# A change to a kernel

A Trainium2 kernel in Tile for eight cores. Each change is traced through the code before it is run; then its result is given, and at the end why.

## The inputs

From the reference program:

~~~python
kernel_name = 'mk_cond_resid_d2_seqx_r2_dbef81'
~~~

The reference program's inputs, by name, type and shape, before any split over the cores:

~~~text
x: bfloat16 [8, 512, 1024]
cond_2048: bfloat16 [8, 1024]
L0_cond_Wq: bfloat16 [16, 512, 32]
L0_cond_Wk: bfloat16 [16, 512, 32]
L0_cond_Wv: bfloat16 [16, 512, 32]
L0_cond_Wo: bfloat16 [512, 512]
L1_cond_coupling: bfloat16 [1024, 1024]
L1_cond_bias: bfloat16 [1024]
~~~

## The kernel

This version passes the check below.

~~~python
from contextlib import ExitStack
import numpy as np
import concourse.bass as bass
from concourse import mybir
from concourse.masks import make_identity
F32 = mybir.dt.float32
F16 = mybir.dt.float16
BF = mybir.dt.bfloat16
ALU = mybir.AluOpType
ACTF = mybir.ActivationFunctionType
AX = mybir.AxisListType
P = 128
H = 0.01
EPS = 0.08
AL = 0.7
BE = 0.8
NB = 8
WC = 32
WF = 64
T_STEPS = 512
NF = T_STEPS // WF
ORDER = [
    0, 1, 2, 4, 3, 12, 26, 8, 5, 27, 13, 14, 62, 6, 16, 9, 15, 7, 63, 28, 17, 10, 64, 29, 30, 31, 18, 32, 34, 19,
    11, 33, 20, 35, 21, 36, 22, 38, 23, 37, 24, 39, 25, 47, 43, 113, 44, 40, 114, 49, 41, 50, 115, 48, 42, 116,
    119, 45, 118, 51, 117, 120, 46, 52, 53, 65, 54, 122, 121, 55, 123, 56, 57, 125, 124, 58, 61, 126, 68, 59, 66,
    70, 69, 134, 71, 127, 60, 148, 136, 130, 135, 149, 137, 128, 131, 73, 138, 72, 74, 151, 67, 184, 139, 132, 75,
    129, 77, 153, 76, 150, 78, 133, 185, 154, 79, 186, 140, 155, 80, 152, 156, 141, 81, 142, 157, 82, 143, 83,
    158, 144, 160, 145, 159, 84, 146, 161, 147, 85, 169, 165, 236, 166, 86, 237, 88, 170, 87, 238, 242, 239, 89,
    162, 173, 171, 241, 163, 172, 243, 167, 174, 240, 90, 168, 164, 91, 187, 92, 93, 102, 175, 95, 176, 245, 94,
    244, 177, 246, 178, 96, 179, 248, 180, 99, 183, 190, 181, 247, 188, 249, 192, 97, 191, 257, 193, 98, 182, 271,
    253, 258, 250, 272, 254, 259, 261, 260, 251, 255, 194, 196, 273, 262, 274, 100, 189, 308, 197, 199, 101, 198,
    103, 252, 277, 200, 309, 104, 256, 201, 276, 275, 105, 310, 278, 203, 202, 263, 204, 106, 279, 264, 265, 280,
    107, 205, 266, 108, 206, 281, 195, 207, 282, 283, 208, 268, 109, 284, 269, 210, 270, 209, 360, 292, 288, 211,
    361, 285, 110, 289, 286, 362, 363, 293, 111, 212, 294, 366, 365, 287, 213, 296, 367, 297, 295, 214, 290, 215,
    298, 291, 224, 299, 217, 300, 369, 216, 368, 311, 301, 370, 364, 302, 267, 218, 303, 372, 304, 112, 221, 307,
    314, 305, 371, 312, 373, 316, 219, 315, 381, 317, 220, 306, 395, 377, 382, 374, 396, 378, 383, 385, 384, 375,
    379, 318, 320, 397, 386, 398, 222, 313, 432, 321, 323, 223, 322, 225, 376, 401, 324, 433, 226, 380, 325, 400,
    399, 227, 434, 402, 327, 326, 228, 387, 328, 229, 403, 388, 389, 404, 230, 329, 390, 231, 330, 405, 319, 331,
    406, 407, 332, 392, 232, 408, 393, 334, 394, 333, 484, 416, 412, 335, 485, 409, 233, 413, 410, 486, 487, 417,
    234, 336, 418, 490, 489, 411, 337, 420, 491, 421, 419, 338, 414, 339, 422, 415, 348, 423, 341, 424, 493, 340,
    492, 435, 425, 494, 488, 426, 391, 342, 427, 496, 428, 235, 345, 431, 438, 429, 495, 436, 497, 440, 343, 439,
    505, 441, 344, 430, 519, 501, 506, 498, 520, 502, 507, 509, 508, 499, 503, 442, 444, 521, 510, 522, 346, 437,
    556, 445, 447, 347, 446, 349, 500, 525, 448, 557, 350, 504, 449, 524, 523, 351, 558, 526, 451, 450, 352, 511,
    452, 353, 527, 512, 513, 528, 354, 453, 514, 355, 454, 529, 443, 530, 455, 532, 531, 456, 516, 356, 517, 458,
    608, 457, 518, 609, 540, 459, 533, 536, 611, 537, 357, 613, 610, 534, 541, 460, 542, 614, 358, 535, 461, 544,
    615, 545, 543, 462, 538, 463, 546, 539, 472, 547, 465, 548, 617, 464, 616, 559, 549, 618, 612, 550, 515, 466,
    551, 620, 552, 469, 555, 562, 553, 619, 359, 560, 621, 564, 467, 563, 629, 565, 468, 554, 643, 625, 630, 622,
    644, 626, 631, 633, 632, 623, 627, 566, 568, 645, 634, 646, 470, 561, 680, 569, 571, 471, 570, 473, 624, 649,
    572, 681, 474, 628, 573, 648, 647, 475, 682, 650, 575, 574, 476, 635, 576, 477, 651, 636, 637, 652, 478, 577,
    638, 479, 578, 653, 567, 654, 579, 656, 655, 580, 640, 480, 641, 582, 730, 581, 642, 731, 664, 583, 657, 660,
    733, 661, 481, 735, 732, 658, 665, 584, 666, 736, 482, 659, 585, 668, 737, 669, 667, 586, 662, 587, 670, 663,
    596, 671, 589, 672, 739, 588, 738, 683, 673, 740, 734, 674, 639, 590, 675, 742, 676, 593, 679, 686, 677, 741,
    483, 684, 743, 688, 591, 687, 751, 689, 592, 678, 765, 747, 752, 744, 766, 748, 753, 755, 754, 745, 749, 690,
    692, 767, 756, 768, 594, 685, 802, 693, 695, 595, 694, 597, 746, 771, 696, 803, 598, 750, 697, 770, 769, 599,
    804, 772, 699, 698, 600, 757, 700, 601, 773, 758, 759, 774, 602, 701, 760, 603, 702, 775, 691, 776, 703, 778,
    777, 704, 762, 604, 763, 706, 852, 705, 764, 853, 786, 707, 779, 782, 855, 783, 605, 857, 854, 780, 787, 708,
    788, 858, 606, 781, 709, 790, 859, 791, 789, 710, 784, 711, 792, 785, 720, 793, 713, 794, 861, 712, 860, 805,
    795, 862, 856, 796, 761, 714, 797, 864, 798, 717, 801, 808, 799, 863, 607, 806, 865, 810, 715, 809, 873, 811,
    716, 800, 948, 869, 874, 866, 949, 870, 875, 877, 876, 867, 871, 812, 814, 950, 878, 951, 718, 807, 721, 815,
    817, 868, 719, 816, 954, 818, 952, 722, 819, 872, 953, 821, 723, 820, 955, 879, 822, 887, 956, 880, 957, 724,
    881, 725, 958, 813, 823, 882, 824, 960, 959, 726, 883, 884, 825, 885, 890, 961, 888, 894, 891, 826, 886, 895,
    889, 898, 969, 827, 899, 828, 965, 970, 892, 966, 973, 900, 962, 829, 727, 974, 830, 963, 967, 893, 728, 831,
    968, 971, 896, 832, 842, 901, 833, 902, 839, 905, 903, 906, 984, 834, 907, 972, 835, 909, 836, 910, 837, 729,
    904, 838, 840, 908, 841, 911, 843, 912, 964, 844, 916, 913, 845, 914, 917, 918, 915, 975, 847, 976, 846, 919,
    977, 897, 978, 920, 848, 980, 921, 983, 981, 849, 922, 982, 923, 850, 924, 927, 925, 928, 938, 931, 926, 929,
    932, 930, 933, 935, 934, 936, 939, 937, 940, 851, 941, 943, 979, 942, 985, 944, 987, 991, 989, 986, 988, 992,
    994, 995, 945, 996, 990, 997, 946, 993, 998, 999, 1002, 1000, 1003, 1001, 1004, 1006, 1007, 1005, 947, 1008,
    1009, 1010, 1013, 1011, 1014, 1017, 1012, 1015, 1018, 1016, 1019, 1020, 1021, 1024, 1022, 1025, 1035, 1028,
    1023, 1026, 1029, 1027, 1030, 1032, 1031, 1033, 1036, 1034, 1037, 1044, 1038, 1039, 1045, 1040, 1041, 1046,
    1042, 1043, 1047, 1048, 1049,
]
def input_shard_spec():
    ax = ("core_a", "core_b", "hbm")
    return {"x": (ax, None, None), "cond_2048": (ax, None)}
def p_coeffs():
    def step(q, k1, k2, k3, p):
        l1 = EPS * (q - BE * p)
        l2 = EPS * (q + H / 2 * k1 - BE * (p + H / 2 * l1))
        l3 = EPS * (q + H / 2 * k2 - BE * (p + H / 2 * l2))
        l4 = EPS * (q + H * k3 - BE * (p + H * l3))
        return p + H / 6 * (l1 + 2 * l2 + 2 * l3 + l4)
    eye = np.eye(5)
    return [step(*eye[i]) for i in range(5)]
def kernel(tc, ins, outs):
    nc = tc.nc
    x, cond, out = ins["x"], ins["cond_2048"], outs[0]
    wq, wk, wv, wo = (ins["L0_cond_W" + c] for c in "qkvo")
    coup, bias = ins["L1_cond_coupling"], ins["L1_cond_bias"]
    CA, _, _, _, RHO = p_coeffs()
    SP = (1 + RHO) * (CA / 2) / 100.0
    V, A, G, PE, SY = nc.vector, nc.scalar, nc.gpsimd, nc.tensor, nc.sync
    def mm(o, l, r, start=False, stop=False):
        PE.matmul(o, l, r, start=start, stop=stop, skip_group_check=True)
    def flat(t):
        return t.rearrange("p b w -> p (b w)")
    with ExitStack() as ctx:
        cp = ctx.enter_context(tc.sbuf_pool(name="const", bufs=1))
        xs = cp.tile([P, 4, 1024], BF, name="xs")
        wqkv = cp.tile([P, 4, 3, 32], BF, name="wqkv")
        wos = cp.tile([P, 4, 512], BF, name="wos")
        mrow = cp.tile([64, 1024], BF, name="mrow")
        mb = cp.tile([P, NB], BF, name="mb")
        bb = cp.tile([P, NB], BF, name="bb")
        ct = cp.tile([P, NB, 1024], BF, name="ct")
        for e in range(4):
            (SY if e % 2 else A).dma_start(xs[:, e, :], x[0, e * P : (e + 1) * P, :])
            if e == 1:
                SY.dma_start(mrow[0:33, :], cond[0:1, :].to_broadcast([33, 1024]))
        for j, w_ in enumerate((wq, wk, wv)):
            (SY if j else A).dma_start(wqkv[:, :, j, :], w_[1].rearrange("(e p) d -> p e d", p=P))
        with nc.allow_non_contiguous_dma("small column loads"):
            SY.dma_start(mb[:], cond[0, :].rearrange("(b p) -> p b", p=P))
            SY.dma_start(bb[:], bias[:].rearrange("(b p) -> p b", p=P))
        A.dma_start(wos[:], wo[:, :].rearrange("(b p) t -> p b t", p=P))
        for b in range(NB):
            SY.dma_start_transpose(out=ct[:, :, b * P : (b + 1) * P], in_=coup[b * P : (b + 1) * P, :])
        i32 = cp.tile([P, P], F32, name="i32")
        def ident(name, scale, dt, eng=None):
            t = cp.tile([P, P], dt, name=name)
            (eng or G).tensor_scalar(t[:], i32[:], float(scale), None, ALU.mult)
            return t
        kap = H * EPS * BE
        hbias = cp.tile([P, 1], F32, name="hbias")
        mcol = cp.tile([P, NB, 1], F32, name="mcol")
        bcol = cp.tile([P, NB, 1], F32, name="bcol")
        c0 = cp.tile([P, NB, 1], F32, name="c0")
        hT = cp.tile([P, 1024], F16, name="hT")
        ws = cp.tile([P, 512], F16, name="ws")
        stat = cp.tile([P, 2 * (NF + 1)], F32, name="stat")
        ones = cp.tile([P, WC], F32, name="ones")
        verdict = cp.tile([1, 1], mybir.dt.int32, name="verdict")
        work = ctx.enter_context(ExitStack())
        sm = work.enter_context(tc.sbuf_pool(name="sm", bufs=1))
        sp = work.enter_context(tc.sbuf_pool(name="st", bufs=1))
        W2 = WC + 2
        tiles, spec, keys = {}, {}, {}
        ops = []
        def decl(tag, shape, dt, pool=sm, bufs=2, zero=None):
            fixed = None
            if zero is not None:
                fixed = []
                for i in range(bufs):
                    t = sp.tile(shape, dt, name=f"{tag}_{i}")
                    G.memset(t[:], zero)
                    fixed.append(t)
            spec[tag] = (shape, dt, pool, bufs, fixed)
        def T(tag, i):
            k = (tag, i)
            if k not in tiles:
                shape, dt, pool, bufs, fixed = spec[tag]
                tiles[k] = fixed[i % bufs] if fixed else pool.tile(shape, dt, name=tag, bufs=bufs)
            return tiles[k]
        rt = sp.tile([P, NB, W2], F32, name="rt")
        G.memset(rt[:], float(RHO))
        G.memset(rt[:, :, 0:2], 0.0)
        CS = [P, NB, WC]
        FS = [P, NB, WF]
        SM = [P, NB, 1]
        W1 = WC + 1
        decl("a2", [P, NB, W1], F32, zero=0.0)
        decl("b2", [P, NB, W1], F32)
        decl("Q2", [P, NB, W1], F32)
        decl("a0", [P, NB, W2], F32, zero=0.0)
        decl("b0", [P, NB, W2], F32, zero=0.0)
        decl("af", [P, NB, WF + 1], F32, zero=0.0)
        for tag in ("G16", "sq0", "ue", "uc", "mu", "ee0", "Tm", "sq", "m_", "rm", "c16", "x0", "tA"):
            decl(tag, CS, F16)
        for tag in ("t",):
            decl(tag, CS, F16)
        decl("T33", [P, NB, WC + 1], F16)
        for tag in ("Q0", "PA"):
            decl(tag, [P, NB, W2], F32)
        decl("g", CS, F32)
        for tag in ("pin", "dG", "ee", "dq", "co", "qc"):
            decl(tag, SM, F32, bufs=4)
        decl("e16", SM, F16)
        for tag in ("q16", "r16", "rh", "v", "am", "k0", "k1", "k2", "k3"):
            decl(tag, FS, F16, bufs=3 if tag in ("q16", "r16", "rh") else 2)
        for tag in ("Tf", "sqf", "mf", "qs"):
            decl(tag, FS, F16, bufs=3)
        for tag in ("qh", "q4b"):
            decl(tag, FS, F16)
        decl("x1", FS, F32, bufs=4)
        decl("uu", FS, F32, bufs=3)
        decl("qF", [P, NB, WF + 1], F32, bufs=2)
        decl("yb", FS, BF)
        decl("mine", [WF, 1026], BF)
        decl("every", [WF, 8, 1026], BF)
        decl("okc", [P, 2], F32, bufs=1)
        decl("okm", [P, 2 * (NF + 1)], F32, bufs=1)
        HS = [P, NB, WC]
        decl("afh", [P, NB, WC + 1], F32, zero=0.0)
        decl("qFh", [P, NB, WC + 1], F32)
        for tag in ("rh", "v", "am", "k0", "k1", "k2", "k3", "qh", "q4b", "Tf", "sqf", "mf", "qs"):
            decl(tag + "h", HS, F16)
        decl("ybh", HS, BF)
        LIM = 15.0**4 / 9
        DSC = float(np.sqrt(LIM / (NB * WF * 1e-2**2)))
        SQS = float(np.sqrt(2.0 / 3.0 / 1e6))
        TH = [1 - CA / 2, 1 - CA / 2 - H * EPS / 2, 1 - CA / 2 - H * EPS / 2, 1 - CA / 2 - H * EPS]
        LA = slice(W2 - 1, W2)
        def bc(ap_, n):
            return ap_.to_broadcast([P, NB, n])
        def start_state():
            V.tensor_scalar(T("pin", -1)[:], mcol[:], (1 - CA / 2) / SP, -AL / BE / SP, ALU.mult, ALU.add)
            ee = T("ee", 0)
            V.scalar_tensor_tensor(ee[:], T("pin", -1)[:], -SP, c0[:], ALU.mult, ALU.add)
            V.tensor_tensor(ee[:], ee[:], bcol[:], ALU.add)
            G.tensor_scalar(T("b0", 0)[:, :, 1:2], mcol[:], 100.0, None, ALU.mult)
            G.tensor_scalar(T("b2", 0)[:, :, 0:1], mcol[:], 100.0, None, ALU.mult)
            g0 = sm.tile(SM, F32, name="g0")
            sq0 = sm.tile(SM, F32, name="sq00")
            V.tensor_tensor(sq0[:], mcol[:], mcol[:], ALU.mult)
            V.tensor_tensor(g0[:], sq0[:], mcol[:], ALU.mult)
            V.scalar_tensor_tensor(ee[:], g0[:], 2.0 / 3.0, ee[:], ALU.mult, ALU.add)
            V.tensor_scalar(sq0[:], sq0[:], -H, 1.0 + H, ALU.mult, ALU.add)
            G.tensor_copy(T("a0", 0)[:, :, 2:W2], bc(sq0[:], WC))
            G.tensor_copy(T("ue", 0)[:], bc(ee[:], WC))
        ET = mybir.EngineType
        with tc.sbuf_pool(name="att", bufs=1) as ap, tc.sbuf_pool(name="attw", bufs=4) as aw, tc.psum_pool(name="aps", bufs=2) as pp, \
                tc.manual_schedule(engines={ET.DVE, ET.Activation, ET.PE, ET.Pool}):
            qa, qb_, ka = (ap.tile([P, 1024], F16, name=n) for n in ("qa", "qb", "ka"))
            wz = ap.tile([P, 512], BF, name="wz")
            V.memset(wz[:], 0.0)
            V.memset(ka[:], 0.0)
            V.memset(qa[:], 0.0)
            make_identity(nc, i32[:])
            G.memset(ka[32:35, :], 1.0)
            G.memset(ka[32:34, :], 32768.0)
            G.memset(qa[32:33, :], 32768.0)
            nmh = ap.tile([P, NB, 3], F16, name="nmh")
            G.memset(nmh[:], 32768.0)
            vs = ap.tile([P, NB, 33], F16, name="vs")
            G.memset(vs[:, :, 32:33], 1.0)
            on1 = ap.tile([P, 1], F32, name="on1")
            G.memset(on1[:], 1.0)
            G.memset(ones[:], 1.0)
            G.memset(hbias[:], H)
            V.memset(qb_[:], 0.0)
            V.memset(hT[:], 0.0)
            V.memset(ws[:], 0.0)
            ib = ident("ib", 1.0, BF, V)
            i16 = ident("i16", 1.0, F16, V)
            sel = cp.tile([P, 32], F32, name="sel")
            V.tensor_tensor(sel[:], i32[:, 0:32], i32[:, 32:64], ALU.add)
            V.tensor_tensor(sel[:], sel[:], i32[:, 64:96], ALU.add)
            selb = cp.tile([P, 32], BF, name="selb")
            V.tensor_tensor(selb[:], sel[:], i32[:, 96:128], ALU.add)
            anyf = ap.tile([64, 1], F32, name="anyf")
            V.tensor_reduce(anyf[32:33, :], mrow[32:33, :], axis=AX.X, op=ALU.max)
            V.tensor_scalar(ka[32:33, :], mrow[32:33, :], anyf[32:33, :], 60000.0, ALU.subtract, ALU.mult)
            pd = pp.tile([P, 512], F32, name="mid")
            for _ in range(10):
                mm(pd[:], wz[:, 0:P], wz[:], start=True, stop=True)
            isq = float(1.0 / np.sqrt(32.0))
            pq = []
            for hf in range(2):
                sl = slice(hf * 512, hf * 512 + 512)
                pq.append(pp.tile([P, 512], F32, name="mid"))
                for e in range(4):
                    mm(pq[hf][0:64, :], wqkv[:, e, 0:2, :].rearrange("p j d -> p (j d)"), xs[:, e, sl], start=(e == 0), stop=(e == 3))
            for hf in range(2):
                sl, so = slice(hf * 512, hf * 512 + 512), slice(512 - hf * 512, 1024 - hf * 512)
                A.activation(ka[0:32, sl], pq[hf][32:64, :], ACTF.Copy)
                V.tensor_scalar(qa[0:32, so], pq[1 - hf][0:32, :], isq, None, ALU.mult)
            pv = pp.tile([P, 512], F32, name="rs", bufs=1)
            pvv = pv[:, 0:256].rearrange("p (s d) -> p s d", d=32)
            for s in range(NB):
                for e in range(4):
                    mm(pvv[:, s, :], xs[:, e, s * P : (s + 1) * P], wqkv[:, e, 2, :], start=(s == 0 and e == 0), stop=(s == NB - 1 and e == 3))
            pd = pp.tile([P, 512], F32, name="ht", bufs=1)
            for _ in range(5):
                mm(pd[:], wz[:, 0:P], wz[:], start=True, stop=True)
            A.activation(vs[:, :, 0:32], pvv, ACTF.Copy)
            G.tensor_copy(qb_[0:32, :], qa[0:32, :])
            V.tensor_copy(mcol[:, :, 0], mb[:])
            V.tensor_scalar(bcol[:, :, 0], bb[:], -AL / BE, None, ALU.add)
            tm0 = ap.tile([P, NB, 1], F16, name="tm0")
            A.activation(tm0[:], mcol[:], ACTF.Tanh)
            nm = ap.tile([P, NB], F32, name="nm")
            def smax(qb):
                ps = pp.tile([P, 1024], F32, name="big")
                for hf in range(2):
                    sl = slice(hf * 512, hf * 512 + 512)
                    for _ in range(2 if 2 <= qb < 5 and hf == 0 else 1):
                        mm(ps[:, sl], qa[:, qb * P : (qb + 1) * P], ka[:, sl], start=True, stop=True)
                V.tensor_reduce(nm[:, qb : qb + 1], ps[:], axis=AX.X, op=ALU.max, negate=True)
            def mrows_v(hf):
                s4 = slice(hf * 4, hf * 4 + 4)
                V.tensor_scalar(nmh[:, s4, 1], nm[:, s4], 1.0 / 32768, None, ALU.mult)
                V.scalar_tensor_tensor(nmh[:, s4, 2], nmh[:, s4, 1], -32768.0, nm[:, s4], ALU.mult, ALU.add)
            def mrows_p(hf):
                pr = pp.tile([P, 512], F32, name="mid")
                for j in range(4):
                    mm(pr[0:3, j * P : (j + 1) * P], nmh[:, hf * 4 + j, :], i16[:], start=(j == 0), stop=(j == 3))
                A.activation(qb_[32:35, hf * 512 : hf * 512 + 512], pr[0:3, 0:512], ACTF.Copy)
            hts, hsb = {}, {}
            def st(hf, kb):
                pst = pp.tile([P, 512], F32, name="mid")
                mm(pst[:], ka[:, kb * P : (kb + 1) * P], qb_[:, hf * 512 : hf * 512 + 512], start=True, stop=True)
                pT = aw.tile([P, 512], F16, name="pT")
                A.activation(pT[:], pst[:], ACTF.Exp)
                return pT
            def hv(hf, kb, pT):
                if kb == 0:
                    hts[hf] = pp.tile([P, 512], F32, name="ht", bufs=1)
                last = kb == NB - 1
                mm(hts[hf][0:33, :], vs[:, kb, :], pT[:], start=(kb == 0), stop=last)
                if last:
                    hsb[hf] = aw.tile([64, 512], F32, name="hsb", bufs=2)
                    A.activation(hsb[hf][0:33, :], hts[hf][0:33, :], ACTF.Copy)
            def fin(hf):
                sl = slice(hf * 512, hf * 512 + 512)
                prs = pp.tile([P, 512], F32, name="mid")
                for j in range(4):
                    mm(prs[:, j : j + 1], hsb[hf][32:33, j * P : (j + 1) * P], on1[32:33, :], start=(j == 0), stop=(j == 3))
                rec = aw.tile([P, 4, 1], F32, name="rec", bufs=2)
                V.reciprocal(rec[:, :, 0], prs[:, 0:4])
                rr = aw.tile([P, 4, 32], F16, name="rr", bufs=2)
                V.tensor_tensor(rr[:], rec[:].to_broadcast([P, 4, 32]), mcol[:, hf * 4 : hf * 4 + 4, :].to_broadcast([P, 4, 32]), ALU.mult)
                pr2 = pp.tile([P, 512], F32, name="mid")
                for j in range(4):
                    mm(pr2[0:32, j * P : (j + 1) * P], rr[:, j, :], i16[:], start=(j == 0), stop=(j == 3))
                V.tensor_tensor(hT[0:32, sl], pr2[0:32, 0:512], hsb[hf][0:32, :], ALU.mult)
            smax(0)
            smax(1)
            pw = pp.tile([P, 512], F32, name="mid")
            for b in range(4):
                mm(pw[0:32, :], selb[:], wos[:, b, :], start=(b == 0), stop=(b == 3))
            A.activation(ws[0:32, :], pw[0:32, :], ACTF.Copy)
            smax(2)
            smax(3)
            mrows_v(0)
            smax(4)
            smax(5)
            mrows_p(0)
            live = []
            def push(kb):
                live.append((0, kb, st(0, kb)))
            def push2(kb):
                pst = pp.tile([P, 1024], F32, name="big")
                for i in range(2):
                    mm(pst[:, i * 512 : i * 512 + 512], ka[:, (kb + i) * P : (kb + i + 1) * P], qb_[:, 512:1024], start=True, stop=True)
                pT = aw.tile([P, 1024], F16, name="pT2", bufs=3)
                A.activation(pT[:], pst[:], ACTF.Exp)
                for i in range(2):
                    live.append((1, kb + i, pT[:, i * 512 : i * 512 + 512]))
            def pop():
                hv(*live.pop(0))
            def init_c(k2):
                for k in (2 * k2, 2 * k2 + 1):
                    for m in range(NB):
                        mm(rc0[:, m : m + 1], ct[:, k, m * P : (m + 1) * P], tm0[:, k, :], start=(k == 0 and m == 0), stop=(k == NB - 1 and m == NB - 1))
            push(0)
            push(1)
            smax(6)
            rc0 = pp.tile([P, 512], F32, name="rs", bufs=1)
            push(2)
            pop()
            init_c(0)
            push(3)
            pop()
            smax(7)
            init_c(1)
            push(4)
            pop()
            init_c(2)
            push(5)
            pop()
            init_c(3)
            push(6)
            pop()
            push(7)
            V.tensor_copy(c0[:, :, 0], rc0[:, 0:NB])
            mrows_v(1)
            pop()
            mrows_p(1)
            pop()
            pop()
            push2(0)
            start_state()
            push2(2)
            fin(0)
            push2(4)
            pop()
            pop()
            push2(6)
            while live:
                pop()
            fin(1)
        with tc.psum_pool(name="ps", bufs=1) as pp:
            def op(eng, dur, fn, r=(), w=(), late=0.0):
                ops.append([eng, dur, fn, tuple(r), tuple(w), late])
            def emit_all():
                assert sorted(ORDER) == list(range(len(ops)))
                with tc.manual_schedule(engines={ET.DVE, ET.Activation, ET.PE, ET.Pool}):
                    for i in ORDER:
                        ops[i][2]()
            W13 = float(np.float16(1.0 / 3.0))
            iw1 = ident("iw1", W13, F16)
            iw2 = ident("iw2", 2 * W13, F16)
            KS = [H / 2 / (3 * W13), H / 2 / (3 * W13), H / (3 * W13), H / 2 / (3 * W13)]
            i2 = ident("i2", 2.0, F16)
            im = ident("im", -1.0, F16)
            decl("Rc", CS, F32, pool=pp, bufs=1)
            decl("R", FS, F32, pool=pp, bufs=3)
            decl("S0", [P, 512], F32, pool=pp, bufs=1)
            decl("S1", [P, 512], F32, pool=pp, bufs=1)
            decl("xc", FS, F32, pool=pp, bufs=1)
            decl("po", [WF, 1024], BF, pool=pp, bufs=1)
            def x1chunk(w):
                sl = slice(w * WF, (w + 1) * WF)
                r0 = (w % 2) * WF
                def pe():
                    xc = T("xc", w)
                    for b in range(NB):
                        mm(xc[:, b, :], xs[:, w // 2, b * P : (b + 1) * P], ib[:, r0 : r0 + WF], start=(b == 0))
                        mm(xc[:, b, :], hT[:, b * P : (b + 1) * P], ws[:, sl], stop=(b == NB - 1))
                op("PE", 0.55, pe, [("Q0", 2 * w - 2)] if w else (), [("xc", w)])
                if w:
                    op("A", 0.48, lambda: A.activation(T("x1", w)[:], T("xc", w)[:], ACTF.Copy), [("xc", w)], [("x1", w)])
                    op("G", 1.0, lambda: G.tensor_tensor(T("uu", w)[:], T("x1", w)[:], bc(bcol[:], WF), ALU.add), [("x1", w)], [("uu", w)])
            def c_window(j):
                w, off = j // 2, (j % 2) * WC
                ku = ("uu", w)
                fsl = slice(off, off + WC)
                if j:
                    op("G", 0.17, lambda: G.tensor_tensor(T("dG", j)[:], T("Q0", j - 1)[:, :, LA], T("Q0", j - 1)[:, :, 1:2], ALU.subtract), [("Q0", j - 1)], [("dG", j)])
                    op("G", 0.57, lambda: G.tensor_tensor(T("G16", j)[:], T("Q0", j - 1)[:, :, 1 : WC + 1], bc(T("dG", j)[:], WC), ALU.add), [("Q0", j - 1), ("dG", j)], [("G16", j)])
                    op("G", 0.2, lambda: G.tensor_scalar(T("ee", j)[:], T("PA", j - 1)[:, :, LA], -SP, None, ALU.mult), [("PA", j - 1)], [("ee", j)])
                    op("A", 0.31, lambda: A.activation(T("sq0", j)[:], T("G16", j)[:], ACTF.Square, scale=SQS), [("G16", j)], [("sq0", j)])
                    op("A", 0.31, lambda: A.activation(T("a0", j)[:, :, 2:W2], T("sq0", j)[:], ACTF.Copy, scale=-150.0 * H, bias=1.0 + H), [("sq0", j)], [("a0", j)])
                    op("V", 0.2, lambda: V.tensor_tensor(T("ee0", j)[:], T("sq0", j)[:], T("G16", j)[:], ALU.mult), [("sq0", j), ("G16", j)], [("ee0", j)])
                    op("G", 0.57, lambda: G.tensor_tensor(T("ue", j)[:], T("uu", w)[:, :, fsl], bc(T("ee", j)[:], WC), ALU.add), [ku, ("ee", j)], [("ue", j)])
                    op("V", 0.2, lambda: V.tensor_tensor(T("ue", j)[:], T("ue", j)[:], T("ee0", j)[:], ALU.add), [("ue", j), ("ee0", j)], [("ue", j)])
                LB = slice(WC, W1)
                if j == 0:
                    op("V", 0.33, lambda: V.tensor_tensor(T("b0", j)[:, :, 2:], T("xc", 0)[:, :, 0:WC], T("ue", j)[:], ALU.add), [("ue", j), ("xc", 0)], [("b0", j)])
                    op("A", 0.48, lambda: A.activation(T("x1", 0)[:], T("xc", 0)[:], ACTF.Copy), [("xc", 0), ("b0", j)], [("x1", 0)])
                    op("V", 0.6, lambda: V.tensor_tensor(T("uu", 0)[:], T("xc", 0)[:], bc(bcol[:], WF), ALU.add), [("xc", 0), ("b0", j)], [("uu", 0)])
                else:
                    op("V", 0.08, lambda: V.tensor_tensor(T("e16", j)[:], T("c16", j - 1)[:, :, WC - 1 : WC], T("c16", j - 1)[:, :, 0:1], ALU.subtract), [("c16", j - 1)], [("e16", j)])
                    op("G", 0.57, lambda: G.tensor_tensor(T("uc", j)[:], T("c16", j - 1)[:], T("ue", j)[:], ALU.add), [("c16", j - 1), ("ue", j)], [("uc", j)])
                    op("V", 0.34, lambda: V.tensor_tensor(T("b0", j)[:, :, 2:], T("uc", j)[:], bc(T("e16", j)[:], WC), ALU.add), [("uc", j), ("e16", j)], [("b0", j)])
                    op("V", 0.07, lambda: V.tensor_copy(T("b0", j)[:, :, 1:2], T("Q2", j - 1)[:, :, LB]), [("Q2", j - 1)], [("b0i", j)])
                    op("G", 0.14, lambda: G.tensor_copy(T("b2", j)[:, :, 0:1], T("Q2", j - 1)[:, :, LB]), [("Q2", j - 1)], [("b2", j)])
                op("V", 0.62, lambda: V.tensor_tensor_scan(flat(T("Q0", j)[:]), flat(T("a0", j)[:]), flat(T("b0", j)[:]), 0.0, ALU.mult, ALU.add), [("a0", j), ("b0", j), ("b0i", j)], [("Q0", j)])
                op("A", 0.31, lambda: A.activation(T("T33", j)[:], T("Q0", j)[:, :, 1:W2], ACTF.Tanh, scale=0.01), [("Q0", j)], [("T33", j)])
                op("V", 0.2, lambda: V.tensor_tensor(T("Tm", j)[:], T("T33", j)[:, :, 0:WC], T("T33", j)[:, :, 1 : WC + 1], ALU.add), [("T33", j)], [("Tm", j)])
                def cm():
                    R, t = T("Rc", j), T("Tm", j)
                    for k in range(NB):
                        for m in range(NB):
                            mm(R[:, m, :], ct[:, k, m * P : (m + 1) * P], t[:, k, :], start=(k == 0 and m == 0), stop=(k == NB - 1 and m == NB - 1))
                op("PE", 1.6, cm, [("Tm", j)], [("Rc", j)])
                op("G", 0.14, lambda: G.tensor_copy(T("Q0", j)[:, :, 0:1], T("pin", j - 1)[:]), [("pin", j - 1), ("Q0", j)], [("Q0p", j)])
                op("V", 0.62, lambda: V.tensor_tensor_scan(flat(T("PA", j)[:])[:, 1:], flat(rt[:])[:, 1:], flat(T("Q0", j)[:])[:, :-1], 0.0, ALU.mult, ALU.add), [("Q0", j), ("Q0p", j)], [("PA", j)])
                op("A", 0.31, lambda: A.activation(T("tA", j)[:], T("PA", j)[:, :, 1 : WC + 1], ACTF.Copy, scale=-SP * (1 - kap / 2)), [("PA", j)], [("tA", j)])
                op("G", 0.62, lambda: G.tensor_tensor(T("r16", w)[:, :, fsl], T("uu", w)[:, :, fsl], T("tA", j)[:], ALU.add), [ku, ("tA", j)], [("r16", w)])
                Qb = lambda: T("Q0", j)[:, :, 1 : WC + 1]
                op("A", 0.31, lambda: A.activation(T("sq", j)[:], Qb(), ACTF.Square, scale=SQS), [("Q0", j)], [("sq", j)])
                op("V", 0.34, lambda: V.scalar_tensor_tensor(T("m_", j)[:], T("sq", j)[:], -H * EPS / 100, Qb(), ALU.add, ALU.mult), [("sq", j), ("Q0", j)], [("m_", j)])
                op("A", 0.4, lambda: A.activation(T("a2", j)[:, :, 1:W1], T("sq", j)[:], ACTF.Exp, scale=-150.0 * H, bias=hbias[:]), [("sq", j)], [("a2", j)])
                op("A", 0.31, lambda: A.activation(T("g", j)[:], T("sq", j)[:], ACTF.Copy, scale=-75.0 * H, bias=1.0 + H / 2), [("sq", j)], [("g", j)])
                if j % 2 and w + 1 >= 3 and w + 1 < NF:
                    op("G", 0.17, lambda: G.tensor_tensor(T("m_", j)[:, :, WC - 1 : WC], T("m_", j)[:, :, WC - 1 : WC], T("co", w + 1)[:], ALU.add), [("m_", j), ("co", w + 1)], [("m_", j)])
                op("G", 0.62, lambda: G.tensor_tensor(T("mu", j)[:], T("uu", w)[:, :, fsl], T("m_", j)[:], ALU.add), [ku, ("m_", j)], [("mu", j)])
                op("V", 0.34, lambda: V.scalar_tensor_tensor(T("rm", j)[:], T("PA", j)[:, :, 1 : WC + 1], -SP, T("mu", j)[:], ALU.mult, ALU.add), [("PA", j), ("mu", j)], [("rm", j)])
                op("A", 0.27, lambda: A.activation(T("c16", j)[:], T("Rc", j)[:], ACTF.Copy, scale=0.5), [("Rc", j)], [("c16", j)])
                op("V", 0.2, lambda: V.tensor_tensor(T("t", j)[:], T("c16", j)[:], T("rm", j)[:], ALU.add), [("c16", j), ("rm", j)], [("t", j)])
                op("V", 0.34, lambda: V.tensor_tensor(T("b2", j)[:, :, 1:W1], T("t", j)[:], T("g", j)[:], ALU.mult), [("t", j), ("g", j)], [("b2", j)])
                op("V", 0.62, lambda: V.tensor_tensor_scan(flat(T("Q2", j)[:]), flat(T("a2", j)[:]), flat(T("b2", j)[:]), 0.0, ALU.mult, ALU.add), [("a2", j), ("b2", j)], [("Q2", j)])
                op("A", 0.31, lambda: A.activation(T("q16", w)[:, :, fsl], T("Q2", j)[:, :, 0:WC], ACTF.Copy, scale=0.01), [("Q2", j)], [("q16", w)])
                op("G", 0.17, lambda: G.tensor_tensor(T("dq", j)[:], T("Q2", j)[:, :, LB], T("Q0", j)[:, :, LA], ALU.subtract), [("Q2", j), ("Q0", j)], [("dq", j)])
                op("G", 0.2, lambda: G.tensor_scalar(T("dq", j)[:], T("dq", j)[:], WC / 3.0, None, ALU.mult), [("dq", j)], [("dq", j)])
                op("G", 0.17, lambda: G.tensor_tensor(T("pin", j)[:], T("dq", j)[:], T("PA", j)[:, :, LA], ALU.add), [("dq", j), ("PA", j)], [("pin", j)])
                if j % 2:
                    op("G", 0.14, lambda: G.tensor_copy(T("qc", w)[:], T("Q2", j)[:, :, LB]), [("Q2", j)], [("qc", w)])
            def f_window(w, t0, wf, split):
                sl = slice(t0, t0 + wf)
                sx = "" if wf == WF else "h"
                loc = slice(t0 % WF, t0 % WF + wf)
                sc = wf / WF
                W_ = t0 // WF
                def X(tag, i=w):
                    return T(tag + sx, i)
                def K(tag, i=w):
                    return (tag + sx, i)
                def q16():
                    return T("q16", W_)[:, :, loc]
                fr = (0.07 + 0.53 * sc, 0.07 + 0.27 * sc, 0.09 + 0.43 * sc)
                hb = [slice(0, 4), slice(4, 8)] if split else [slice(0, 8)]
                pt = 1.0 / len(hb)
                op("A", fr[2], lambda: A.activation(X("rh")[:], T("r16", W_)[:, :, loc], ACTF.Copy, scale=H / 2), [("r16", W_)], [K("rh")])
                op("G", 0.05 + 1.1 * sc, lambda: G.tensor_tensor(X("qh")[:], X("rh")[:], q16(), ALU.add), [K("rh"), ("q16", W_)], [K("qh")])
                op("G", 0.05 + 1.1 * sc, lambda: G.tensor_tensor(X("q4b")[:], X("qh")[:], X("rh")[:], ALU.add), [K("rh"), K("qh")], [K("q4b")])
                for i in range(4):
                    n = 4 * w + i
                    src = (lambda: T("R", n - 1)[:, :, 0:wf]) if False else None
                    for h, bs in enumerate(hb):
                        tq = "q16" if i == 0 else "qs" + sx
                        nq = W_ if i == 0 else n
                        if i:
                            base = "q4b" if i == 3 else "qh"
                            op("A", 0.09 + 0.4 * sc * pt, lambda i=i, n=n, bs=bs: A.activation(X(f"k{i - 1}")[:, bs, :], T("R", n - 1)[:, bs, 0:wf], ACTF.Copy, scale=KS[i - 1]), [("R", n - 1)], [(f"k{i - 1}{sx}{h}", w), K(f"k{i - 1}")])
                            op("V", 0.07 + 0.27 * sc * pt, lambda i=i, n=n, bs=bs, base=base: V.tensor_tensor(X("qs", n)[:, bs, :], X(f"k{i - 1}")[:, bs, :], X(base)[:, bs, :], ALU.add), [(f"k{i - 1}{sx}{h}", w), K(base)], [(f"qs{sx}{h}", n), K("qs", n)])
                        def Q(n=n, i=i, bs=bs):
                            return T("q16", W_)[:, bs, loc] if i == 0 else X("qs", n)[:, bs, :]
                        qk = ("q16", W_) if i == 0 else (f"qs{sx}{h}", n)
                        op("A", 0.09 + 0.43 * sc * pt, lambda n=n, bs=bs, Q=Q: A.activation(X("Tf", n)[:, bs, :], Q(), ACTF.Tanh), [qk], [(f"Tf{sx}{h}", n), K("Tf", n)])
                        def cmm(n=n, h=h, bs=bs):
                            R, t = T("R", n), X("Tf", n)
                            for k in range(bs.start, bs.stop):
                                for m in range(NB):
                                    mm(R[:, m, 0:wf], ct[:, k, m * P : (m + 1) * P], t[:, k, :], start=(k == 0 and m == 0))
                        op("PE", (2.11 if wf == WF else 1.72) * pt, cmm, [(f"Tf{sx}{h}", n)], [("R", n)])
                    qk = [("q16", W_)] if i == 0 else [(f"qs{sx}{h}", n) for h in range(len(hb))]
                    def Qf(n=n, i=i):
                        return q16() if i == 0 else X("qs", n)[:]
                    op("A", fr[2], lambda n=n, Qf=Qf: A.activation(X("sqf", n)[:], Qf(), ACTF.Square, scale=float(1 / np.sqrt(3.0))), qk, [K("sqf", n)])
                    op("V", fr[0], lambda n=n, i=i, Qf=Qf: V.scalar_tensor_tensor(X("mf", n)[:], X("sqf", n)[:], -float(TH[i]), Qf(), ALU.add, ALU.mult), [K("sqf", n)] + qk, [K("mf", n)])
                    op("PE", 0.26 * sc, lambda n=n: mm(T("R", n)[:, :, 0:wf], im[:], X("mf", n)[:], stop=True), [K("mf", n)], [("R", n)])
                    if i == 0:
                        op("A", 0.12 + 0.49 * sc, lambda n=n: A.activation(X("k3")[:], X("sqf", n)[:], ACTF.Square, accum_out=stat[:, 2 * w : 2 * w + 1]), [K("sqf", n)], [("q4s", w), K("k3"), ("stat", 0)])
                        op("V", 0.07 + 0.13 * sc, lambda n=n: V.tensor_scalar(X("am")[:], X("sqf", n)[:], -3 * H, H, ALU.mult, ALU.add), [K("sqf", n)], [K("am")])
                        op("V", fr[1], lambda: V.tensor_tensor(X("v")[:], X("am")[:], q16(), ALU.mult), [K("am"), ("q16", W_)], [K("v")])
                        op("A", fr[2], lambda: A.activation(X("af")[:, :, 1:], X("am")[:], ACTF.Copy, bias=1.0), [K("am")], [K("af")])
                    if i == 3:
                        op("A", 0.09 + 0.4 * sc, lambda n=n: A.activation(X("k3")[:], T("R", n)[:, :, 0:wf], ACTF.Copy, scale=KS[3]), [("R", n)], [K("k3")])
                prev = (lambda bs: mcol[:, bs, :]) if w == 0 else (lambda bs: T(qf_tag[w - 1], w - 1)[:, bs, qf_w[w - 1] : qf_w[w - 1] + 1])
                pk = (qf_tag[w - 1], w - 1) if w else ("none", 0)
                qf_tag[w], qf_w[w] = "qF" + sx, wf
                for h in range(2):
                    bs = slice(4 * h, 4 * h + 4)
                    def s_pe1(h=h, bs=bs):
                        sv = T(f"S{h}", w)[:, 0 : 4 * (wf + 1)].rearrange("p (b w) -> p b w", w=wf + 1)
                        mm(sv[:, :, 1:], i2[:], X("rh")[:, bs, :], start=True)
                        mm(sv[:, :, 1:], im[:], X("v")[:, bs, :])
                        for i, wt in enumerate((iw1, iw2, iw1)):
                            mm(sv[:, :, 1:], wt[:], X(f"k{i}")[:, bs, :])
                    def s_pe2(h=h, bs=bs):
                        sv = T(f"S{h}", w)[:, 0 : 4 * (wf + 1)].rearrange("p (b w) -> p b w", w=wf + 1)
                        mm(sv[:, :, 1:], iw1[:], X("k3")[:, bs, :])
                        mm(sv[:, :, 0:1], i32[:], prev(bs), stop=True)
                    op("PE", 0.7 * sc, s_pe1, [K("rh"), K("v"), K("k0"), K("k1"), K("k2")], [(f"S{h}", w)])
                    op("PE", 0.05 + 0.2 * sc, s_pe2, [K("k3"), pk], [(f"S{h}", w)])
                    op("V", 0.06 + 0.54 * sc, lambda h=h, bs=bs: V.tensor_tensor_scan(flat(X("qF")[:, bs, :]), flat(X("af")[:, bs, :]), T(f"S{h}", w)[:, 0 : 4 * (wf + 1)], 0.0, ALU.mult, ALU.add), [K("af"), (f"S{h}", w)], [(f"qF{h}{sx}", w), K("qF")])
                if wf == WF and w + 3 < NF:
                    op("V", 0.08, lambda: V.scalar_tensor_tensor(T("co", w + 3)[:], T("qF", w)[:, :, WF : WF + 1], 100.0, T("qc", w)[:], ALU.mult, ALU.subtract), [("qF", w), ("qc", w)], [("co", w + 3)])
                    if w + 2 >= 3:
                        op("V", 0.08, lambda: V.tensor_tensor(T("co", w + 3)[:], T("co", w + 3)[:], T("co", w + 2)[:], ALU.subtract), [("co", w + 3), ("co", w + 2)], [("co", w + 3)])
                last = w == NF
                if last:
                    op("V", fr[0], lambda: V.tensor_tensor(X("v")[:], X("qF")[:, :, 0:wf], q16(), ALU.subtract), [K("qF"), ("q16", W_)], [("dd", w), K("v")])
                else:
                    op("G", 0.05 + 1.17 * sc, lambda: G.tensor_tensor(X("v")[:], X("qF")[:, :, 0:wf], q16(), ALU.subtract), [K("qF"), ("q16", W_)], [("dd", w), K("v")])
                op("A", 0.18 + 0.43 * sc, lambda: A.activation(X("v")[:], X("v")[:], ACTF.Square, scale=DSC, accum_out=stat[:, 2 * w + 1 : 2 * w + 2]), [K("v")], [("dsq", w), K("v"), ("stat", 0)])
                tm, te, cl = "mine", "every", slice(0, 1026 if last else 1024)
                if last:
                    op("V", 0.2, lambda: V.tensor_scalar(T("okm", 0)[:], stat[:], LIM, None, ALU.is_lt), [("stat", 0)], [("okm", 0)])
                    op("V", 0.2, lambda: V.tensor_reduce(T("okc", 0)[:, 0:1], T("okm", 0)[:], axis=AX.X, op=ALU.min), [("okm", 0)], [("okc", 0)])
                    op("PE", 0.1, lambda: mm(T("Rc", 2 * NF)[0:WC, 0, 0:1], ones[:], T("okc", 0)[:, 0:1], start=True, stop=True), [("okc", 0)], [("Rc", 2 * NF)])
                    op("V", 0.1, lambda: V.tensor_scalar(T("mine", w)[0:WC, 1024:1026], T("Rc", 2 * NF)[0:WC, 0, 0:1].to_broadcast([WC, 2]), 127.5, None, ALU.is_gt), [("Rc", 2 * NF)], [("flag", w)])
                op("G", 0.05 + 1.17 * sc, lambda: G.tensor_tensor(X("yb")[:], X("qF")[:, :, 1:], T("x1", W_)[:, :, loc], ALU.add), [K("qF"), ("x1", W_)], [K("yb")])
                def tr():
                    po, yb = T("po", w), X("yb")
                    for b in range(NB):
                        PE.transpose(po[0:wf, b * P : (b + 1) * P], yb[:, b, :], ib[:])
                op("PE", 0.6, tr, [K("yb")], [("po", w)])
                op("A", 0.9, lambda: A.activation(T(tm, w)[0:wf, 0:1024], T("po", w)[0:wf, :], ACTF.Copy), [("po", w)], [(tm, w)])
                def bcast():
                    every, mine = T(te, w)[0:wf, :, cl], T(tm, w)[0:wf, cl]
                    with tc.collective(replica_groups=[list(range(8))], shared_outs=[every], sems=1) as cc:
                        (recv,) = cc.sems
                        cc.remote_dma_broadcast_einops(every, mine, remote_sem=recv, repeat="R p f -> S p R f")
                        cc.wait_inc(recv, 16, acquire=[every])
                op("D", 2.9 * sc + 0.1, bcast, [(tm, w), ("flag", w)], [(te, w)], late=1.5)
                op("D", 3.2 * sc + 0.1, lambda: SY.dma_start(out[:, sl, :].rearrange("b t n -> t b n"), T(te, w)[0:wf, :, 0:1024]), [(te, w)], [("out", w)], late=2.0)
                if last:
                    op("V", 0.1, lambda: V.tensor_reduce(verdict[:], T(te, w)[0:1, :, 1024], axis=AX.X, op=ALU.min), [(te, w)], [("verdict", 0)])
            qf_tag, qf_w = {}, {}
            x1chunk(0)
            for w in range(NF):
                c_window(2 * w)
                if w == NF - 1:
                    f_window(w, w * WF, WC, True)
                c_window(2 * w + 1)
                if w + 1 < NF:
                    x1chunk(w + 1)
                    f_window(w, w * WF, WF, False)
                else:
                    f_window(w + 1, w * WF + WC, WC, True)
            emit_all()
        work.close()
        ok = nc.values_load(verdict[:], min_val=0, max_val=1)
        with tc.If(ok == 0):
            with tc.sbuf_pool(name="seq", bufs=1) as qp, tc.psum_pool(name="sps", bufs=1) as pp:
                xt = qp.tile([P, NB, T_STEPS], F32, name="xt")
                tb = qp.tile([P, NB, WF], BF, name="tb")
                mine = qp.tile([WF, 1024], BF, name="mineq")
                every = qp.tile([WF, 8, 1024], BF, name="everyq")
                S1 = [P, NB, 1]
                q, p, qs, ps_, qa_, pa_, k, l, u = (qp.tile(S1, F32, name="s_" + n) for n in ("q", "p", "qs", "ps", "qa", "pa", "k", "l", "u"))
                th = qp.tile(S1, F16, name="s_th")
                pr = pp.tile(S1, F32, name="pr")
                for w in range(NF):
                    sl = slice(w * WF, (w + 1) * WF)
                    r0 = (w % 2) * WF
                    xc = pp.tile([P, NB, WF], F32, name="xcq", bufs=2)
                    for b in range(NB):
                        mm(xc[:, b, :], xs[:, w // 2, b * P : (b + 1) * P], ib[:, r0 : r0 + WF], start=(b == 0))
                        mm(xc[:, b, :], hT[:, b * P : (b + 1) * P], ws[:, sl], stop=(b == NB - 1))
                    V.tensor_copy(xt[:, :, sl], xc[:])
                V.tensor_copy(q[:], mcol[:])
                V.tensor_scalar(p[:], mcol[:], -AL / BE, None, ALU.add)
                with tc.For_i(0, T_STEPS, 1) as i:
                    now = xt[:, :, bass.ds(i, 1)]
                    V.tensor_tensor(u[:], now, bcol[:], ALU.add)
                    for s, (c, wt) in enumerate(((0.5, 1), (0.5, 2), (1, 2), (0, 1))):
                        a, b_ = (q, p) if s == 0 else (qs, ps_)
                        A.activation(th[:], a[:], ACTF.Tanh)
                        for kk in range(NB):
                            for m in range(NB):
                                mm(pr[:, m, :], ct[:, kk, m * P : (m + 1) * P], th[:, kk, :], start=(kk == 0 and m == 0), stop=(kk == NB - 1 and m == NB - 1))
                        V.tensor_tensor(k[:], a[:], a[:], ALU.mult)
                        V.tensor_scalar(k[:], k[:], -1.0 / 3.0, 1.0, ALU.mult, ALU.add)
                        V.tensor_tensor(k[:], k[:], a[:], ALU.mult)
                        V.tensor_tensor(k[:], k[:], u[:], ALU.add)
                        V.tensor_tensor(k[:], k[:], b_[:], ALU.subtract)
                        V.tensor_tensor(k[:], k[:], pr[:], ALU.add)
                        V.scalar_tensor_tensor(l[:], b_[:], -BE, a[:], ALU.mult, ALU.add)
                        V.scalar_tensor_tensor(qa_[:], k[:], H / 6 * wt, (qa_ if s else q)[:], ALU.mult, ALU.add)
                        V.scalar_tensor_tensor(pa_[:], l[:], EPS * H / 6 * wt, (pa_ if s else p)[:], ALU.mult, ALU.add)
                        if c:
                            V.scalar_tensor_tensor(qs[:], k[:], H * c, q[:], ALU.mult, ALU.add)
                            V.scalar_tensor_tensor(ps_[:], l[:], EPS * H * c, p[:], ALU.mult, ALU.add)
                    V.tensor_scalar(q[:], qa_[:], 20.0, -20.0, ALU.min, ALU.max)
                    V.tensor_scalar(p[:], pa_[:], 20.0 - AL / BE, -20.0 - AL / BE, ALU.min, ALU.max)
                    V.tensor_tensor(now, now, q[:], ALU.add)
                for w in range(NF):
                    sl = slice(w * WF, (w + 1) * WF)
                    V.tensor_copy(tb[:], xt[:, :, sl])
                    po = pp.tile([WF, 1024], BF, name="poq")
                    for b in range(NB):
                        PE.transpose(po[:, b * P : (b + 1) * P], tb[:, b, :], ib[:])
                    A.activation(mine[:], po[:], ACTF.Copy)
                    with tc.collective(replica_groups=[list(range(8))], shared_outs=[every[:]], sems=1) as cc:
                        (recv,) = cc.sems
                        cc.remote_dma_broadcast_einops(every[:], mine[:], remote_sem=recv, repeat="R p f -> S p R f")
                        cc.wait_inc(recv, 16, acquire=[every[:]])
                    SY.dma_start(out[:, sl, :].rearrange("b t n -> t b n"), every[:])
~~~

## The check

Each version is built for the chip and then run in the instruction-level simulator with its race detector on. The run must end, and the outputs must be finite and agree with the reference within bounds. A version can fail by a data race, a semaphore race, a deadlock, NaN or inf, wrong values, a read of memory that it has not written, or a refusal by the build. The simulator fills memory that was never written with NaN and refuses most reads of bytes that still belong to an earlier tile. Tile gives a tile its slot at its first write; tiles of one tag take their slots in the order in which the code first writes them, while other ready work may be reordered; a deadlock over slots is found when the kernel is built. The race detector takes semaphore waits and drains, with what follows from them, as order. Queue order serves between TensorE's matmuls and transposes, except in the row-tile case below; on another engine it does not order a compute instruction's write after an earlier compute instruction's read, whatever the distance. It also counts as data races, when nothing orders them, two engines on one PSUM bank and 32-partition quadrant, reads included; two matmuls from different row tiles of one tiling mode into one bank and quadrant; and two Pool instructions in which different Q7 cores both read or both write the same 16 partitions, the cores being counted from each operand's start partition. A wait on an engine's compute instruction covers its earlier compute instructions. Most reads of SBUF or PSUM bytes last written under another tensor's name are refused, padding included.

## Change 1, to the kernel above

~~~diff
--- before.py
+++ after.py
@@ -102,12 +102,13 @@
         mb = cp.tile([P, NB], BF, name="mb")
         bb = cp.tile([P, NB], BF, name="bb")
         ct = cp.tile([P, NB, 1024], BF, name="ct")
+        for j, w_ in enumerate((wq, wk)):
+            (SY if j else A).dma_start(wqkv[:, :, j, :], w_[1].rearrange("(e p) d -> p e d", p=P))
         for e in range(4):
             (SY if e % 2 else A).dma_start(xs[:, e, :], x[0, e * P : (e + 1) * P, :])
             if e == 1:
                 SY.dma_start(mrow[0:33, :], cond[0:1, :].to_broadcast([33, 1024]))
-        for j, w_ in enumerate((wq, wk, wv)):
-            (SY if j else A).dma_start(wqkv[:, :, j, :], w_[1].rearrange("(e p) d -> p e d", p=P))
+        SY.dma_start(wqkv[:, :, 2, :], wv[1].rearrange("(e p) d -> p e d", p=P))
         with nc.allow_non_contiguous_dma("small column loads"):
             SY.dma_start(mb[:], cond[0, :].rearrange("(b p) -> p b", p=P))
             SY.dma_start(bb[:], bias[:].rearrange("(b p) -> p b", p=P))
@@ -232,7 +233,7 @@
             G.memset(nmh[:], 32768.0)
             vs = ap.tile([P, NB, 33], F16, name="vs")
             G.memset(vs[:, :, 32:33], 1.0)
-            on1 = ap.tile([P, 1], F32, name="on1")
+            on1 = ap.tile([P, 1], F16, name="on1")
             G.memset(on1[:], 1.0)
             G.memset(ones[:], 1.0)
             G.memset(hbias[:], H)
@@ -263,13 +264,13 @@
                 sl, so = slice(hf * 512, hf * 512 + 512), slice(512 - hf * 512, 1024 - hf * 512)
                 A.activation(ka[0:32, sl], pq[hf][32:64, :], ACTF.Copy)
                 V.tensor_scalar(qa[0:32, so], pq[1 - hf][0:32, :], isq, None, ALU.mult)
-            pv = pp.tile([P, 512], F32, name="rs", bufs=1)
+            pv = pp.tile([P, 512], F32, name="ht")
             pvv = pv[:, 0:256].rearrange("p (s d) -> p s d", d=32)
             for s in range(NB):
                 for e in range(4):
                     mm(pvv[:, s, :], xs[:, e, s * P : (s + 1) * P], wqkv[:, e, 2, :], start=(s == 0 and e == 0), stop=(s == NB - 1 and e == 3))
-            pd = pp.tile([P, 512], F32, name="ht", bufs=1)
-            for _ in range(5):
+            pd = pp.tile([P, 512], F32, name="ht")
+            for _ in range(2):
                 mm(pd[:], wz[:, 0:P], wz[:], start=True, stop=True)
             A.activation(vs[:, :, 0:32], pvv, ACTF.Copy)
             G.tensor_copy(qb_[0:32, :], qa[0:32, :])
@@ -303,21 +304,26 @@
                 return pT
             def hv(hf, kb, pT):
                 if kb == 0:
-                    hts[hf] = pp.tile([P, 512], F32, name="ht", bufs=1)
+                    hts[hf] = pp.tile([P, 512], F32, name="ht")
                 last = kb == NB - 1
                 mm(hts[hf][0:33, :], vs[:, kb, :], pT[:], start=(kb == 0), stop=last)
-                if last:
-                    hsb[hf] = aw.tile([64, 512], F32, name="hsb", bufs=2)
-                    A.activation(hsb[hf][0:33, :], hts[hf][0:33, :], ACTF.Copy)
-            def fin(hf):
-                sl = slice(hf * 512, hf * 512 + 512)
+            def evac(hf):
+                rs16 = aw.tile([64, 512], F16, name="rs16", bufs=1)
+                hsb[hf] = aw.tile([64, 512], F32, name="hsb", bufs=2)
+                A.activation(rs16[32:33, :], hts[hf][32:33, :], ACTF.Copy)
+                A.activation(hsb[hf][0:32, :], hts[hf][0:32, :], ACTF.Copy)
+                return rs16
+            def fin1(hf, rs16):
                 prs = pp.tile([P, 512], F32, name="mid")
                 for j in range(4):
-                    mm(prs[:, j : j + 1], hsb[hf][32:33, j * P : (j + 1) * P], on1[32:33, :], start=(j == 0), stop=(j == 3))
+                    mm(prs[:, j : j + 1], rs16[32:33, j * P : (j + 1) * P], on1[32:33, :], start=(j == 0), stop=(j == 3))
                 rec = aw.tile([P, 4, 1], F32, name="rec", bufs=2)
                 V.reciprocal(rec[:, :, 0], prs[:, 0:4])
                 rr = aw.tile([P, 4, 32], F16, name="rr", bufs=2)
                 V.tensor_tensor(rr[:], rec[:].to_broadcast([P, 4, 32]), mcol[:, hf * 4 : hf * 4 + 4, :].to_broadcast([P, 4, 32]), ALU.mult)
+                return rr
+            def fin2(hf, rr):
+                sl = slice(hf * 512, hf * 512 + 512)
                 pr2 = pp.tile([P, 512], F32, name="mid")
                 for j in range(4):
                     mm(pr2[0:32, j * P : (j + 1) * P], rr[:, j, :], i16[:], start=(j == 0), stop=(j == 3))
@@ -347,47 +353,49 @@
                     live.append((1, kb + i, pT[:, i * 512 : i * 512 + 512]))
             def pop():
                 hv(*live.pop(0))
-            def init_c(k2):
-                for k in (2 * k2, 2 * k2 + 1):
-                    for m in range(NB):
+            def init_c(lo, hi):
+                for m in range(lo, hi):
+                    for k in range(NB):
                         mm(rc0[:, m : m + 1], ct[:, k, m * P : (m + 1) * P], tm0[:, k, :], start=(k == 0 and m == 0), stop=(k == NB - 1 and m == NB - 1))
+            rc0 = pp.tile([P, 512], F32, name="ht")
+            init_c(0, 4)
+            smax(6)
             push(0)
             push(1)
-            smax(6)
-            rc0 = pp.tile([P, 512], F32, name="rs", bufs=1)
+            smax(7)
             push(2)
             pop()
-            init_c(0)
             push(3)
             pop()
-            smax(7)
-            init_c(1)
             push(4)
-            pop()
-            init_c(2)
+            init_c(4, 8)
+            pop()
             push(5)
             pop()
-            init_c(3)
+            mrows_v(1)
+            V.tensor_copy(c0[:, :, 0], rc0[:, 0:NB])
             push(6)
             pop()
+            mrows_p(1)
             push(7)
-            V.tensor_copy(c0[:, :, 0], rc0[:, 0:NB])
-            mrows_v(1)
-            pop()
-            mrows_p(1)
-            pop()
+            start_state()
             pop()
             push2(0)
-            start_state()
+            pop()
+            pop()
+            rs16 = evac(0)
             push2(2)
-            fin(0)
+            rr = fin1(0, rs16)
+            pop()
+            pop()
             push2(4)
+            fin2(0, rr)
             pop()
             pop()
             push2(6)
             while live:
                 pop()
-            fin(1)
+            fin2(1, fin1(1, evac(1)))
         with tc.psum_pool(name="ps", bufs=1) as pp:
             def op(eng, dur, fn, r=(), w=(), late=0.0):
                 ops.append([eng, dur, fn, tuple(r), tuple(w), late])
~~~

### Trace

**1. Hunks in order.**
- DMA issue: the wq and wk loads into `wqkv[:, :, 0:2, :]` move ahead of `xs` and `mrow`. The wv load follows on SY into index 2.
- `on1`: F32 becomes F16.
- `pv`: moves from tag "rs" (bufs=1) to "ht". `pd` drops its bufs=1, so "ht" takes the pool's 2. Dummy matmuls go from 5 to 2.
- `hv` loses its copy. `evac` adds `rs16` ([64,512] F16, bufs=1) and copies `hsb` rows 0 to 31 only. `fin` is split into `fin1` and `fin2`.
- `init_c` now runs m outermost. `rc0` moves to tag "ht". `smax(6)`, `smax(7)`, `mrows_*(1)`, `start_state` and the pops are resequenced.

**2. Loads.** Does any byte of `wqkv` lose its writer? `enumerate((wq, wk))` writes indices 0 and 1, and `SY.dma_start(wqkv[:, :, 2, :], ...)` writes 2. The readers are `wqkv[:, e, 0:2, :]` and `wqkv[:, e, 2, :]`, so every read is covered. All the transposing DMAs remain on SY, which keeps a single transpose stream. Tile orders consumers after each load's completion rather than by queue position. This closes.

**3. PSUM space.** "mid" is 2 x 2 KiB, or 2 banks. "big" is 2 x 4 KiB, or 4 banks. "ht" is 2 x 2 KiB, or 2 banks. "rs" no longer exists. The total is 8 of 8 banks, the same as the former 2+4+1+1. The later pool "ps" is untouched.

**4. "ht" slots.** First writes come in the order `pv`, `pd`, `rc0`, `hts[0]`, `hts[1]`. `pv` and `pd` take the two slots.
- `rc0` needs one back. `A.activation(vs[:, :, 0:32], pvv, ACTF.Copy)` is earlier on ACT and depends only on PE work already issued.
- `hts[0]` is first written at the first pop. `pd` has no reader, so its matmuls suffice.
- `hts[1]` is first written by the pop after `fin1(0, rs16)`. `V.tensor_copy(c0[:, :, 0], rc0[:, 0:NB])` was emitted after `init_c(4, 8)` and well before that pop.

Could PE, kept in code order, block ahead of a releasing reader that needs later PE work? The c0 copy waits for `init_c(4, 8)` and, through DVE order, for `mrows_v(1)`, which needs `smax(7)`. All of these are earlier on PE. There is no cycle.

**5. Pops and rotating tiles.** Pushes 0, 1, 2, then pop 0; push 3, pop 1; push 4, pop 2; push 5, pop 3; push 6, pop 4; push 7, pop 5; `push2(0)`, pops 6 and 7. At most three `pT` tiles are live, against four slots. `evac(0)` then follows pop 7, so `hts[0]` is complete. `push2(2)`; pops (1,0) and (1,1); `push2(4)`; pops (1,2) and (1,3); `push2(6)`. The fourth `pT2` reuses the first one's slot, whose two readers are already popped. `while live` pops (1,4) to (1,7), and only then does `evac(1)` run. Every "mid" and "big" tile has its reader in the same helper, before that tag's next-but-one tile. This closes.

**6. `init_c` accumulation.** In the first trip, m=0 k=0 carries `start`, which clears the bank's bits; the write fills column 0, and k=1..7 add to it. At m=1 k=0 column 1's bit is still clear, so the write overwrites and later ones add. The middle trip m=4 belongs to the second call and carries no `start`; columns 0 to 3 are already complete. The last, m=7 k=7, carries `stop`. Does another `start` hit that bank between the calls? The pushes use "mid", `smax` uses "big", and `hts[0]` has the other "ht" bank. No, and all 64 products are summed. `tm0` is written by ACT before the call, and `ct` by DMAs that the matmuls wait for. `rc0` is bound before the closure is called.

**7. The second half's softmax rows.** `mrows_v(1)` reads `nm[:, 4:8]`. Columns 4 and 5 come from earlier calls, and 6 and 7 from `smax(6)` and `smax(7)`, both now before it. `mrows_p(1)` writes `qb_[32:35, 512:1024]`, while push 7 reads columns 0 to 511. `push2(0)`, the first reader of the upper half, comes later. This closes.

**8. `evac` and `fin1`.** `rs16` is written only on partition 32 and read only as `rs16[32:33, ...]`. `hsb` is written on 0 to 31 and read only as `hsb[hf][0:32, :]`. No NaN row is reachable. The one `rs16` slot is rewritten by `evac(1)` after the four matmuls of `fin1(0)`, and Tile carries that dependency; those matmuls are much earlier on PE, so nothing cycles.

Both matmul operands are F16, each with one partition at start 32. The four share one row tile and write separate columns of one bank, the first with `start`. ACT's two reads of `hts` share an engine. `hts[1]` has a different bank, so PE may write it meanwhile.

Is F16 enough for a row sum? The scores have their maximum removed, so the sum is roughly between 1 and 1024: no overflow, and relative rounding near 2^-11. That is small beside the bf16 weights and the bf16 output.

**9. `start_state` moved.** It needs `c0`, copied before push 6, plus `bcol` and `mcol`. Its Pool instructions keep their mutual order and targets. `on1` is still filled by Pool from partition 0. This closes.

**10. SBUF bytes per partition,** padded to 32. Const: 37248. "st": 13824.

"sm": 137920. The declared tag "x0" is never used in `T`, so it takes no slot; including it would add 1024.

"att": 6144+1024+64+544+4x32 = 7904. "attw": pT 4096, pT2 6144, hsb 4096, rec 64, rr 512, and now `rs16` 1024, giving 15936.

The total is 37248+13824+137920+7904+15936 = 212832. The limit is 224-16, or about 208 KiB. It fits only just, if at all: the Trainium skill gives the 208 KiB only as approximate. A few small builder constants could eat this margin. `rs16` at bufs=2 would exceed it.

**11. Weighing.** No ordering, slot or value fault was found. The riskiest new access is `rc0` sharing "ht" with `hts[1]`, closed by the c0 copy ahead of the first `(1, 0)` pop. The remaining doubt is the thin SBUF margin of step 10, which would show as a build refusal. The forecast is a pass.

Verdict before the run: it passes the check (chance of passing: 83 in 100).

### Result

The version passed the check.

## Why change 1 passed

A near version deadlocked:

~~~text
concourse.bass_interp.DeadlockException: Deadlock detected!
Tile mid_226 (needed by I-227, InstMatmult from kernel.py::93) is waiting for a slot of tag 'mid' (without tag= or offset=, a tile's tag is its name) of pool 'aps' (bufs=2); all of that tag's slots are held by mid_210, mid_221.
If the tiles on a line above must be live at the same time, raise bufs= for their tag or give some of them another tag.
Core 0, ins I-228, InstMatmult from kernel.py::93 deadlocked waiting for instruction I-227, InstMatmult from kernel.py::93 to start in instruction I-228
[cut]
~~~

From that version to this one:

~~~diff
--- before.py
+++ after.py
@@ -270,4 +270,5 @@
                 for e in range(4):
                     mm(pvv[:, s, :], xs[:, e, s * P : (s + 1) * P], wqkv[:, e, 2, :], start=(s == 0 and e == 0), stop=(s == NB - 1 and e == 3))
+            pd = pp.tile([P, 512], F32, name="ht")
             for _ in range(2):
                 mm(pd[:], wz[:, 0:P], wz[:], start=True, stop=True)
~~~

The easiest place to break is the name `pd`. It is first bound to a tile of tag "mid" (bufs=2) and gets ten dummy matmuls. `pq[0]` takes the other "mid" slot, and `pq[1]` needs the first one back. That works only if the first `pd` has no later access. `pd = pp.tile([P, 512], F32, name="ht")` ensures it: the next dummy matmuls, `mm(pd[:], wz[:, 0:P], wz[:], start=True, stop=True)`, write a different tile.

The near version lacks that line, so those two matmuls, issued after the `pvv` matmuls, still write the first `pd`. Its release then depends on PE work that stands behind the `pq[1]` matmuls in the manual schedule, and those wait for its slot.

The message fits. After mid_210, ten matmuls and `pq[0]`'s allocation lead to mid_221; four matmuls later comes mid_226, needed by I-227. So mid_210 is likely `pd`, mid_221 `pq[0]` and mid_226 `pq[1]`. I-228 merely waits behind I-227.

The deciding rule comes from the message (all slots of the tag held) and from the code's order: a tile keeps its slot until its last access. The near version gives no program, so nothing of it reaches a chip.

The trace in hindsight. The forecast was right. Step 4 decided it in part: it lists `pv` and the second `pd` as the first "ht" tiles and finds no cycle there, but never says that the rebinding frees the first `pd` for `pq[1]`. Step 5 is false: "Every "mid" and "big" tile has its reader in the same helper". The first `pd` is a "mid" tile with no reader, and `pq[0]`, `pq[1]` and `pw` are read outside any helper; only the end of `pd`'s writes frees its slot. The byte sums of step 10 recount to 212832, within about 208 KiB. The pass settles that doubt for the build: the kernel fits.

To carry over. When a change edits a line that rebinds a tile variable, check which tile the following writes reach, and whether that late write holds a slot needed by a matmul earlier in a fixed PE order.
